# A change to a kernel

A Trainium2 kernel in raw Bass. Each change is traced through the code before it is run; then its result is given, and at the end why.

## The inputs

From the reference program:

~~~python
kernel_name = 'mk_xattn_seq_d2_seqx_r8_a694d0'
~~~

The reference program's inputs, by name, type and shape:

~~~text
x: float32 [16, 256, 128]
ctx_1024: float32 [16, 1601, 128]
mask_BxSxS_ik0: int32 [16, 256, 256]
mask_BxSxS2_if1: int32 [16, 256, 1601]
L0_xattn_sa_wq: float32 [128, 128]
L0_xattn_sa_bq: float32 [128]
L0_xattn_sa_wk: float32 [128, 128]
L0_xattn_sa_bk: float32 [128]
L0_xattn_sa_wv: float32 [128, 128]
L0_xattn_sa_bv: float32 [128]
L0_xattn_sa_wo: float32 [128, 128]
L0_xattn_sa_bo: float32 [128]
L0_xattn_ca_wq: float32 [128, 128]
L0_xattn_ca_bq: float32 [128]
L0_xattn_ca_wk: float32 [128, 128]
L0_xattn_ca_bk: float32 [128]
L0_xattn_ca_wv: float32 [128, 128]
L0_xattn_ca_bv: float32 [128]
L0_xattn_ca_wo: float32 [128, 128]
L0_xattn_ca_bo: float32 [128]
L0_xattn_ln1_g: float32 [128]
L0_xattn_ln1_b: float32 [128]
L0_xattn_ln2_g: float32 [128]
L0_xattn_ln2_b: float32 [128]
L0_xattn_ln3_g: float32 [128]
L0_xattn_ln3_b: float32 [128]
L0_xattn_router_w: float32 [128, 8]
L0_xattn_router_b: float32 [8]
L0_xattn_e_w1: float32 [8, 128, 512]
L0_xattn_e_b1: float32 [8, 512]
L0_xattn_e_w2: float32 [8, 512, 128]
L0_xattn_e_b2: float32 [8, 128]
L1_xattn_norm1_w: float32 [128]
L1_xattn_norm2_w: float32 [128]
L1_xattn_norm3_w: float32 [128]
L1_xattn_sa_wq: float32 [128, 128]
L1_xattn_sa_wk: float32 [128, 128]
L1_xattn_sa_wv: float32 [128, 128]
L1_xattn_sa_wo: float32 [128, 128]
L1_xattn_ca_wq: float32 [128, 128]
L1_xattn_ca_wk: float32 [128, 128]
L1_xattn_ca_wv: float32 [128, 128]
L1_xattn_ca_wo: float32 [128, 128]
L1_xattn_gate_w: float32 [8, 128]
L1_xattn_exp_w1: float32 [8, 512, 128]
L1_xattn_exp_w2: float32 [8, 128, 512]
L1_xattn_sh_w1: float32 [512, 128]
L1_xattn_sh_w2: float32 [128, 512]
~~~

## The kernel

This version passes the check below.

~~~python
from contextlib import ExitStack
import numpy as np
import concourse.bass as bass
from concourse import mybir
F32 = mybir.dt.float32
F32R = mybir.dt.float32r
BF16 = mybir.dt.bfloat16
I32 = mybir.dt.int32
U32 = mybir.dt.uint32
ALU = mybir.AluOpType
ACT = mybir.ActivationFunctionType
AX = mybir.AxisListType.X
B, S, D, SK = 16, 256, 128, 1601
H, HD = 16, 8
P = 128
QT = S // P
HG = 4
NG = H // HG
GR = HG * HD
QROWS = 3 * GR
MROW = QROWS
KROWS = QROWS + 1
VW = HD + 1
VCOLS = H * VW
VPAD = 32 - VW
CHUNK = 402
E0, E1, FF, TOPK = 8, 8, 512, 2
NF = FF // P
EPS = 1e-5
BIG = 2.0 ** 100
SCALE = float(1.0 / np.sqrt(np.float32(HD)))
LOOPS = B // 2
def spans(n, step):
    return [(a, min(step, n - a)) for a in range(0, n, step)]
class Counter:
    def __init__(self, ctx, nc, name, step=1):
        self.sem, self.step, self.value = ctx.enter_context(nc.semaphore(name)), step, 0
    def after(self, instruction):
        instruction.then_inc(self.sem, self.step)
        self.value += self.step
        return (self, self.value)
class Ring:
    def __init__(self, buffers):
        self.buffers = buffers
        self.restart()
    def restart(self):
        self.free = [(n, None) for n in range(len(self.buffers))]
    def take(self):
        slot, mark = self.free.pop(0)
        return slot, self.buffers[slot], mark
    def release(self, slot, mark):
        self.free.append((slot, mark))
def until_free(ring):
    while not ring.free:
        yield 0.4
def alternate(*streams):
    now = [0.0] * len(streams)
    live = list(range(len(streams)))
    while live:
        k = min(live, key=lambda n: now[n])
        try:
            now[k] += next(streams[k])
        except StopIteration:
            live.remove(k)
            continue
        yield now[k]
def build(nc, t, out):
    with ExitStack() as ctx:
        program(ctx, nc, t, out)
def program(ctx, nc, t, out):
    pe, dve, act, pool, sp = nc.tensor, nc.vector, nc.scalar, nc.gpsimd, nc.sync
    def sb(name, shape, dtype=F32):
        return ctx.enter_context(nc.sbuf_tensor(name, shape, dtype))
    ident = sb("ident", [P, P])
    ident_b = sb("ident_b", [P, P], BF16)
    head_sel = sb("head_sel", [QROWS, HG])
    iota = sb("iota", [P, E0])
    causal_q = sb("causal_q", [P, QT, S], BF16)
    causal_k = sb("causal_k", [P, QT, S], BF16)
    w_split = sb("w_split", [P, 2, 3, NG, QROWS])
    w_key = sb("w_key", [P, 2, D])
    w_val = sb("w_val", [P, 2, 2, VCOLS])
    w_out = sb("w_out", [P, 2, 2, D])
    b_q = sb("b_q", [QROWS, 2, 3, NG])
    b_k = sb("b_k", [P, 2])
    b_val = sb("b_val", [P, 2, 2, VCOLS])
    rows = sb("rows", [P, 13, D])
    router = sb("router", [P, 2, E0])
    router_b = sb("router_b", [P, E0])
    b_hid = sb("b_hid", [P, E0, NF])
    b_eo = sb("b_eo", [E0, D])
    halves = sb("halves", [P, 2])
    ctxT = sb("ctxT", [P, SK])
    k_hi = sb("k_hi", [P, SK], F32R)
    k_lo = sb("k_lo", [P, SK], F32R)
    mask_int = sb("mask_int", [P, 7 * S], I32)
    probs = Ring([sb(f"probs{n}", [P, HG, S]) for n in range(2)])
    hidden = Ring([sb(f"hidden{n}", [P, NF, S]) for n in range(1)])
    q_diag = Ring([sb(f"q_diag{n}", [KROWS, HG, S], F32R) for n in range(3)])
    experts = Ring([sb(f"expert{n}", [P, 2, FF]) for n in range(2)])
    neg_max_row = Ring([sb(f"neg_max_row{n}", [HG, S], F32R) for n in range(3)])
    junk = sb("junk", [P, 512], BF16)
    cross_bias = Ring([(sb("mask_bias_q", [P, QT, SK], BF16), sb("mask_bias_k", [P, 13, S], BF16))])
    scores = Ring([ctx.enter_context(nc.psum_tensor(f"scores{n}", [P, HG, S], F32)) for n in range(2)])
    small = Ring([ctx.enter_context(nc.psum_tensor(f"small{n}", [P, 512], F32)) for n in range(3)])
    sums = Ring([ctx.enter_context(nc.psum_tensor(f"sums{n}", [P, 512], F32)) for n in range(1)])
    c_pe, c_dve, c_act, c_pool = (Counter(ctx, nc, n) for n in ("c_pe", "c_dve", "c_act", "c_pool"))
    counters = [c_pe, c_dve, c_act, c_pool]
    def dma_counter(name):
        c = Counter(ctx, nc, name, 16)
        counters.append(c)
        return c
    c_ctx, c_kdup, c_mask, c_setup = map(dma_counter, ("c_ctx", "c_kdup", "c_mask", "c_setup"))
    c_expert = [dma_counter(f"c_expert{n}") for n in range(len(experts.buffers))]
    c_maxrow = [dma_counter(f"c_maxrow{n}") for n in range(len(q_diag.buffers))]
    reached = {}
    def wait(engine, *marks):
        for mark in marks:
            if mark is None:
                continue
            counter, value = mark
            key = (id(engine), id(counter))
            if reached.get(key, 0) < value:
                engine.wait_ge(counter.sem, value)
                reached[key] = value
    w_loads = [(ident, "ident"), (head_sel, "head_sel"), (iota, "iota"), (w_split, "w_split"), (w_key, "w_key"), (w_val, "w_val"),
               (w_out, "w_out"), (b_q, "b_q"), (b_k, "b_k"), (b_val, "b_val"), (rows, "rows"),
               (router, "router"), (router_b, "router_b"), (b_hid, "b_hid"), (b_eo, "b_eo"), (halves, "halves")]
    for tile, name in w_loads:
        loaded = c_setup.after(sp.dma_start(tile[:], t[name]))
    for n, name in enumerate(("causal_q", "causal_k")):
        loaded = c_setup.after(sp.dma_start(probs.buffers[n][:, 0:QT, :], t[name]))
    wait(dve, loaded)
    c_dve.after(dve.tensor_copy(causal_q[:], probs.buffers[0][:, 0:QT, :]))
    c_dve.after(dve.tensor_copy(causal_k[:], probs.buffers[1][:, 0:QT, :]))
    c_dve.after(dve.tensor_copy(ident_b[:], ident[:]))
    class Stream:
        def __init__(self, n):
            self.n = n
            self.x = sb(f"x{n}", [P, QT, D])
            self.xT = sb(f"xT{n}", [P, S])
            self.q = sb(f"q{n}", [QROWS, NG, S], F32R)
            self.ks = sb(f"ks{n}", [KROWS, NG, S], F32R)
            self.vs = sb(f"vs{n}", [P, QT * VCOLS + VPAD])
            self.kc = sb(f"kc{n}", [KROWS, NG, SK], F32R)
            self.vc = sb(f"vc{n}", [P, 13 * VCOLS + VPAD])
            self.o = sb(f"o{n}", [P, NG, S])
            self.tmp = sb(f"tmp{n}", [P, QT, D])
            self.tmpT = sb(f"tmpT{n}", [P, S])
            self.chunk_max = sb(f"chunk_max{n}", [P, QT * HG, 4])
            self.neg_max = sb(f"neg_max{n}", [P, QT * HG])
            self.stats = sb(f"stats{n}", [P, QT, 6])
            self.mean_var = sb(f"mean_var{n}", [P, QT, 2])
            self.rstd = sb(f"rstd{n}", [P, QT])
            self.rden = sb(f"rden{n}", [P, QT, H])
            self.lg = sb(f"lg{n}", [P, QT, E0])
            self.top = sb(f"top{n}", [P, QT, 8])
            self.idx = sb(f"idx{n}", [P, QT, 8], U32)
            self.idxf = sb(f"idxf{n}", [P, QT, 8])
            self.gate = sb(f"gate{n}", [P, QT, 4])
            self.pick = sb(f"pick{n}", [P, QT, E0])
            self.comb = sb(f"comb{n}", [P, QT, E0 + 1])
            self.mself_q = sb(f"mself_q{n}", [P, QT, S], BF16)
            self.mself_k = sb(f"mself_k{n}", [P, QT, S], BF16)
            self.c_x = dma_counter(f"c_x{n}")
            self.c_kc = dma_counter(f"c_kc{n}")
            self.c_out = dma_counter(f"c_out{n}")
        def restart(self):
            self.xT_read = self.ks_read = self.vs_read = self.kc_read = self.vc_read = self.q_read = None
            self.neg_max_read = self.o_read = self.tmp_read = self.tmpT_read = self.comb_read = None
            self.group = {}
    streams = [Stream(0), Stream(1)]
    for st in streams:
        c_dve.after(dve.memset(st.ks[MROW:KROWS].bitcast(F32), 1.0))
        c_dve.after(dve.memset(st.kc[MROW:KROWS].bitcast(F32), 1.0))
        c_dve.after(dve.memset(st.vs[:], 0.0))
        c_dve.after(dve.memset(st.vc[:], 0.0))
    nc.all_engine_barrier()
    for c in counters:
        sp.sem_clear(c.sem)
        c.value = 0
    nc.all_engine_barrier()
    reached.clear()
    for ring in (probs, hidden, q_diag, experts, neg_max_row, scores, small, sums, cross_bias):
        ring.restart()
    def transpose_state(st, source, ready):
        slot, ps, free = small.take()
        wait(pe, ready, free)
        for qt in range(QT):
            last = pe.transpose(ps[:, qt * P:(qt + 1) * P], source[:, qt, :], ident[:])
        st.tmp_read = turned = c_pe.after(last)
        wait(act, turned, st.xT_read)
        st.xT_ready = c_act.after(act.activation(st.xT[:], ps[:, 0:S], ACT.Copy))
        small.release(slot, st.xT_ready)
    def inverse_root(st, ready):
        wait(pool, ready)
        return c_pool.after(pool.tensor_tensor(st.rstd[:], st.mean_var[:, :, 1], halves[:], ALU.pow))
    def layer_norm(st, ready, gain, bias):
        wait(dve, ready)
        for qt in range(QT):
            done = c_dve.after(dve.bn_stats(st.stats[:, qt, :], st.x[:, qt, :]))
        wait(dve, done)
        for qt in range(QT):
            done = c_dve.after(dve.bn_aggr(st.mean_var[:, qt, :], st.stats[:, qt, :]))
        wait(dve, done)
        done = c_dve.after(dve.tensor_scalar(st.mean_var[:, :, 1], st.mean_var[:, :, 1], EPS, None, ALU.add))
        rooted = inverse_root(st, done)
        wait(dve, rooted)
        for qt in range(QT):
            done = c_dve.after(dve.tensor_scalar(st.x[:, qt, :], st.x[:, qt, :], st.mean_var[:, qt, 0:1],
                                                 st.rstd[:, qt:qt + 1], ALU.subtract, ALU.mult))
        wait(dve, done)
        done = c_dve.after(dve.tensor_tensor(st.x[:], st.x[:], wide(rows[:, gain, :], QT), ALU.mult))
        wait(dve, done)
        return c_dve.after(dve.tensor_tensor(st.x[:], st.x[:], wide(rows[:, bias, :], QT), ALU.add))
    def wide(ap, n):
        return ap.unsqueeze(1).to_broadcast([ap.shape[0], n, ap.shape[1]])
    def rms_norm(st, ready, gain):
        wait(dve, ready, st.tmp_read)
        for qt in range(QT):
            done = c_dve.after(dve.tensor_tensor_reduce(st.tmp[:, qt, :], st.x[:, qt, :], st.x[:, qt, :], 1.0 / D,
                                                        EPS, ALU.mult, ALU.add, st.mean_var[:, qt, 1:2]))
        rooted = inverse_root(st, done)
        wait(dve, rooted)
        for qt in range(QT):
            done = c_dve.after(dve.scalar_tensor_tensor(
                out=st.tmp[:, qt, :], in0=st.x[:, qt, :], scalar=st.rstd[:, qt:qt + 1], in1=rows[:, gain, :],
                op0=ALU.mult, op1=ALU.mult))
        return done
    def project_split(st, weight, bias, dest, lo_rows, dest_free):
        slot, ps, free = scores.take()
        wait(pe, st.xT_ready, free)
        for g in range(NG):
            last = pe.matmul(ps[0:QROWS, g, :], weight[:, g, :], st.xT[:], start=True, stop=True)
        st.xT_read = projected = c_pe.after(last)
        wait(dve, projected, *dest_free)
        for g in range(NG):
            high = c_dve.after(dve.tensor_scalar(dest[0:QROWS, g, :], ps[0:QROWS, g, :], bias[:, g:g + 1], None,
                                                 ALU.add))
        a, b = lo_rows
        wait(dve, high)
        for g in range(NG):
            done = c_dve.after(dve.scalar_tensor_tensor(
                out=dest[a:b, g, :], in0=ps[a:b, g, :], scalar=bias[a:b, g:g + 1],
                in1=dest[a:b, g, :].bitcast(F32), op0=ALU.add, op1=ALU.subtract))
        scores.release(slot, done)
        return done
    def self_values(st, layer):
        slot, ps, free = small.take()
        wait(pe, st.xT_ready, free)
        for kt in range(QT):
            last = pe.matmul(ps[:, kt * VCOLS:(kt + 1) * VCOLS], st.xT[:, kt * P:(kt + 1) * P],
                             w_val[:, layer, 0, :], start=True, stop=True)
        st.xT_read = made = c_pe.after(last)
        wait(dve, made, st.vs_read)
        n = QT * VCOLS
        done = c_dve.after(dve.tensor_tensor(st.vs[:, 0:n].rearrange("p (k v) -> p k v", k=QT),
                                             ps[:, 0:n].rearrange("p (k v) -> p k v", k=QT),
                                             wide(b_val[:, layer, 0, :], QT), ALU.add))
        small.release(slot, done)
        return done
    def maxima(st, g, keys, keys_ready, n_keys, mask, mask_ready):
        yield from until_free(q_diag)
        slot, qd, free = q_diag.take()
        wait(pool, st.q_ready, free)
        for j in range(HG):
            built = c_pool.after(pool.tensor_scalar(qd[0:QROWS, j, :], st.q[:, g, :].bitcast(F32),
                                                    head_sel[:, j:j + 1], 1.0, ALU.mult, ALU.mult))
        if g == NG - 1:
            st.q_read = built
        wait(pe, built, keys_ready)
        wait(dve, mask_ready, st.neg_max_read)
        parts = [(min(k0, max(n_keys - CHUNK, 0)), min(CHUNK, n_keys)) for k0, _ in spans(n_keys, CHUNK)]
        yield 1.0
        for qt in range(QT):
            for j in range(HG):
                for c, (k0, kn) in enumerate(parts):
                    pslot, ps, pfree = small.take()
                    wait(pe, pfree)
                    made = c_pe.after(pe.matmul(ps[:, 0:kn], qd[0:QROWS, j, qt * P:(qt + 1) * P],
                                                keys[0:QROWS, g, k0:k0 + kn], start=True, stop=True))
                    wait(dve, made)
                    result = st.chunk_max[:, qt * HG + j, c:c + 1]
                    if mask is None:
                        done = dve.tensor_reduce(result, ps[:, 0:kn], AX, ALU.max)
                    else:
                        done = dve.tensor_tensor_reduce(ps[:, 0:kn], ps[:, 0:kn], mask[:, qt, k0:k0 + kn], 1.0,
                                                        -3e38, ALU.add, ALU.max, result)
                    done = c_dve.after(done)
                    small.release(pslot, done)
                    yield 0.45 * kn / CHUNK
        wait(dve, done)
        negated = c_dve.after(dve.tensor_reduce(st.neg_max[:], st.chunk_max[:, :, 0:len(parts)], AX, ALU.max,
                                                negate=True))
        yield 0.5
        pslot, ps, pfree = small.take()
        wait(pe, negated, pfree)
        for qt in range(QT):
            last = pe.transpose(ps[0:HG, qt * P:(qt + 1) * P], st.neg_max[:, qt * HG:(qt + 1) * HG], ident[:])
        st.neg_max_read = turned = c_pe.after(last)
        rslot, row, rfree = neg_max_row.take()
        wait(act, turned, rfree)
        copied = c_act.after(act.activation(row[:], ps[0:HG, 0:S], ACT.Copy))
        small.release(pslot, copied)
        wait(act, copied)
        placed = c_maxrow[slot].after(act.dma_start(qd[MROW:KROWS, :, :].bitcast(F32), row[:].bitcast(F32)))
        neg_max_row.release(rslot, placed)
        st.group[g] = (slot, qd, placed)
        yield 2.0
    def exponentials(st, g, keys, n_keys, values, values_ready, mask):
        slot, qd, placed = st.group[g]
        yield from until_free(sums)
        oslot, acc, ofree = sums.take()
        parts = spans(n_keys, P)
        waiting = []
        def weigh():
            kt, kn, pslot, pr, expd = waiting.pop(0)
            wait(pe, expd)
            if kt == 0:
                wait(pe, ofree, values_ready)
            for j in range(HG):
                v0 = kt * VCOLS + (g * HG + j) * VW
                last = pe.matmul(acc[32 * j:32 * j + 32, 0:S], values[0:kn, v0:v0 + 32], pr[0:kn, j, :],
                                 start=kt == 0, stop=kt == len(parts) - 1)
            st.summed = c_pe.after(last)
            probs.release(pslot, st.summed)
        for kt, (k0, kn) in enumerate(parts):
            sslot, ps, sfree = scores.take()
            wait(pe, placed, sfree)
            for half in range(2):
                pair = slice(2 * half, 2 * half + 2)
                last = pe.matmul(ps[0:kn, pair, :], keys[:, g, k0:k0 + kn], qd[:, pair, :], start=True,
                                 stop=mask is None)
                if mask is not None:
                    last = pe.matmul(ps[0:kn, pair, :], ident_b[0:kn, 0:kn], wide(mask[0:kn, kt, :], 2),
                                     start=False, stop=True)
            st.keys_read = made = c_pe.after(last)
            pslot, pr, pfree = probs.take()
            wait(act, made, pfree)
            expd = c_act.after(act.activation(pr[0:kn], ps[0:kn], ACT.Exp, scale=SCALE))
            scores.release(sslot, expd)
            waiting.append((kt, kn, pslot, pr, expd))
            if len(waiting) > 1:
                weigh()
            yield 1.0
        q_diag.release(slot, st.keys_read)
        weigh()
        wait(act, st.summed, st.o_read)
        st.o_ready = c_act.after(act.activation(st.o[:, g, :], acc[:, 0:S], ACT.Copy))
        sums.release(oslot, st.o_ready)
        yield 0.5
    def attention(st, layer, cross, keys, keys_ready, n_keys, values, values_ready, mask_q, mask_k, mask_ready,
                  bias_row, residual_ready):
        wait(pool, residual_ready)
        st.x_ready = c_pool.after(pool.tensor_tensor(st.x[:], st.x[:], wide(rows[:, bias_row, :], QT), ALU.add))
        yield from maxima(st, 0, keys, keys_ready, n_keys, mask_q, mask_ready)
        wait(pe, mask_ready)
        for g in range(NG):
            steps = [exponentials(st, g, keys, n_keys, values, values_ready, mask_k)]
            if g + 1 < NG:
                steps.append(maxima(st, g + 1, keys, keys_ready, n_keys, mask_q, mask_ready))
            before = 0.0
            for now in alternate(*steps):
                yield max(now - before, 0.0)
                before = max(now, before)
        st.values_read = st.summed
        for qt in range(QT):
            slot, ps, free = small.take()
            wait(pe, st.o_ready, free)
            for g in range(NG):
                last = pe.transpose(ps[:, g * P:(g + 1) * P], st.o[:, g, qt * P:(qt + 1) * P], ident[:])
            st.o_read = turned = c_pe.after(last)
            by_head = ps[:].rearrange("p (h c) -> p h c", h=H)
            wait(dve, turned, st.tmp_read)
            inverted = c_dve.after(dve.reciprocal(st.rden[:, qt, :], by_head[:, :, HD]))
            wait(dve, inverted)
            done = c_dve.after(dve.tensor_tensor(
                st.tmp[:, qt, :].rearrange("p (h c) -> p h c", h=H), by_head[:, :, 0:HD],
                st.rden[:, qt, :].unsqueeze(2).to_broadcast([P, H, HD]), ALU.mult))
            small.release(slot, done)
        yield 2.0
        slot, ps, free = small.take()
        wait(pe, done, free)
        for qt in range(QT):
            last = pe.transpose(ps[:, qt * P:(qt + 1) * P], st.tmp[:, qt, :], ident[:])
        st.tmp_read = turned = c_pe.after(last)
        wait(act, turned, st.tmpT_read)
        copied = c_act.after(act.activation(st.tmpT[:], ps[:, 0:S], ACT.Copy))
        small.release(slot, copied)
        yield 1.5
        slot, ps, free = small.take()
        wait(pe, copied, free)
        for qt in range(QT):
            last = pe.matmul(ps[:, qt * D:(qt + 1) * D], st.tmpT[:, qt * P:(qt + 1) * P],
                             w_out[:, layer, int(cross), :], start=True, stop=True)
        st.tmpT_read = made = c_pe.after(last)
        wait(dve, made, st.x_ready)
        st.x_ready = c_dve.after(dve.tensor_tensor(st.x[:].rearrange("p a d -> p (a d)"), ps[:, 0:QT * D],
                                                   st.x[:].rearrange("p a d -> p (a d)"), ALU.add))
        small.release(slot, st.x_ready)
        yield 1.5
    def self_attention(st, layer, mask_q, mask_k, mask_ready, bias_row, residual_ready):
        k_done = project_split(st, w_split[:, layer, 1], b_q[:, layer, 1, :], st.ks, (GR, 2 * GR), [st.ks_read])
        yield 2.0
        st.q_ready = project_split(st, w_split[:, layer, 0], b_q[:, layer, 0, :], st.q, (2 * GR, 3 * GR),
                                   [st.q_read])
        v_done = self_values(st, layer)
        yield 2.5
        yield from attention(st, layer, False, st.ks, k_done, S, st.vs, v_done, mask_q, mask_k, mask_ready,
                             bias_row, residual_ready)
        st.ks_read = st.keys_read
        st.vs_read = st.values_read
    def cross_attention(st, layer, mask_q, mask_k, mask_ready, bias_row, residual_ready):
        st.q_ready = project_split(st, w_split[:, layer, 2], b_q[:, layer, 2, :], st.q, (2 * GR, 3 * GR),
                                   [st.q_read])
        yield 2.5
        yield from attention(st, layer, True, st.kc, st.kc_ready, SK, st.vc, st.vc_ready, mask_q, mask_k,
                             mask_ready, bias_row, residual_ready)
        st.kc_read = st.keys_read
        st.vc_read = st.values_read
    def context(st, layer, batch):
        wait(sp, shared["ctx_read"])
        loaded = c_ctx.after(sp.dma_start(ctxT[:], t["ctxT"][bass.ds(batch, 1)].rearrange("a p n -> (a p) n")))
        yield 4.0
        for k0, kn in spans(SK, CHUNK):
            slot, ps, free = small.take()
            wait(pe, loaded, free)
            made = c_pe.after(pe.matmul(ps[:, 0:kn], w_key[:, layer, :], ctxT[:, k0:k0 + kn], start=True,
                                        stop=True))
            wait(dve, made, shared["staged_read"])
            high = c_dve.after(dve.tensor_scalar(k_hi[:, k0:k0 + kn], ps[:, 0:kn], b_k[:, layer:layer + 1], None,
                                                 ALU.add))
            wait(dve, high)
            low = c_dve.after(dve.scalar_tensor_tensor(
                out=k_lo[:, k0:k0 + kn], in0=ps[:, 0:kn], scalar=b_k[:, layer:layer + 1],
                in1=k_hi[:, k0:k0 + kn].bitcast(F32), op0=ALU.add, op1=ALU.subtract))
            small.release(slot, low)
            yield 1.2
        wait(sp, low, st.kc_read)
        for g in range(NG):
            for part, source in enumerate((k_hi, k_lo, k_hi)):
                st.kc_ready = st.c_kc.after(sp.dma_start(st.kc[part * GR:(part + 1) * GR, g, :].bitcast(F32),
                                                         source[g * GR:(g + 1) * GR, :].bitcast(F32)))
        shared["staged_read"] = st.kc_ready
        tiles = spans(SK, P)
        for first in range(0, len(tiles), 3):
            some = tiles[first:first + 3]
            kn = some[0][1]
            slot, ps, free = small.take()
            wait(pe, loaded, free)
            for n, (k0, _) in enumerate(some):
                last = pe.matmul(ps[0:kn, n * VCOLS:(n + 1) * VCOLS], ctxT[:, k0:k0 + kn], w_val[:, layer, 1, :],
                                 start=True, stop=True)
            shared["ctx_read"] = made = c_pe.after(last)
            wait(dve, made, st.vc_read)
            w = len(some)
            st.vc_ready = c_dve.after(dve.tensor_tensor(
                st.vc[0:kn, first * VCOLS:(first + w) * VCOLS].rearrange("p (k v) -> p k v", k=w),
                ps[0:kn, 0:w * VCOLS].rearrange("p (k v) -> p k v", k=w),
                wide(b_val[0:kn, layer, 1, :], w), ALU.add))
            small.release(slot, st.vc_ready)
            yield 0.7
    def mask_bias(st, source, dest, dest_free):
        k, n = dest.shape[0], dest.shape[1] * dest.shape[2]
        view = mask_int[0:k, 0:n].rearrange("p (a b) -> p a b", a=dest.shape[1])
        wait(sp, shared["mask_read"])
        loaded = c_mask.after(sp.dma_start(view, source))
        wait(pool, loaded, dest_free)
        shared["mask_read"] = done = c_pool.after(pool.tensor_scalar(dest, view, 0, -BIG, ALU.is_equal, ALU.mult))
        return done
    def self_masks(st, batch):
        b = bass.ds(batch, 1)
        mask_bias(st, t["mself"][b].rearrange("a (q p) k -> (a p) q k", p=P), st.mself_q[:], None)
        yield 3.0
        st.mself_ready = mask_bias(st, t["mselfT"][b].rearrange("a (q p) k -> (a p) q k", p=P), st.mself_k[:],
                                   None)
        yield 3.0
    def cross_masks(st, batch):
        b = bass.ds(batch, 1)
        yield from until_free(cross_bias)
        _, (mask_bias_q, mask_bias_k), masks_read = cross_bias.take()
        st.cross_bias = mask_bias_q, mask_bias_k
        for qt in range(QT):
            mask_bias(st, t["mcross"][b, qt * P:(qt + 1) * P, :].rearrange("a p k -> p a k"),
                      mask_bias_q[:, qt:qt + 1, :], masks_read)
            yield 8.0
        full = SK // P
        for k0, kn in ((0, 6), (6, full - 6)):
            mask_bias(st, t["mcrossT"][b, k0 * P:(k0 + kn) * P, :].rearrange("a (q p) k -> (a p) q k", p=P),
                      mask_bias_k[:, k0:k0 + kn, :], None)
            yield 8.0
        st.mcross_ready = mask_bias(st, t["mcrossT"][b, full * P:SK, :].rearrange("a p k -> p a k"),
                                    mask_bias_k[0:SK - full * P, full:full + 1, :], None)
        yield 3.0
    def route(st, layer, ready):
        slot, ps, free = small.take()
        wait(pe, st.xT_ready, free)
        for qt in range(QT):
            last = pe.matmul(ps[:, qt * E0:(qt + 1) * E0], st.xT[:, qt * P:(qt + 1) * P], router[:, layer, :],
                             start=True, stop=True)
        made = c_pe.after(last)
        wait(dve, made)
        logits = ps[:, 0:QT * E0].rearrange("p (q e) -> p q e", q=QT)
        if layer == 0:
            done = c_dve.after(dve.tensor_tensor(st.lg[:], logits, wide(router_b[:], QT), ALU.add))
        else:
            done = c_dve.after(dve.tensor_copy(st.lg[:], logits))
        small.release(slot, done)
        if layer == 0:
            wait(dve, done)
            done = c_dve.after(dve.tensor_reduce(st.gate[:, :, 0], st.lg[:], AX, ALU.max))
            wait(dve, done)
            done = c_dve.after(dve.tensor_tensor(st.lg[:], st.lg[:],
                                                 st.gate[:, :, 0:1].to_broadcast([P, QT, E0]), ALU.subtract))
            wait(act, done)
            done = c_act.after(act.activation(st.lg[:], st.lg[:], ACT.Exp))
            wait(dve, done)
            done = c_dve.after(dve.tensor_reduce(st.gate[:, :, 0], st.lg[:], AX, ALU.add))
            wait(dve, done)
            done = c_dve.after(dve.reciprocal(st.gate[:, :, 1], st.gate[:, :, 0]))
            wait(dve, done)
            done = c_dve.after(dve.tensor_tensor(st.lg[:], st.lg[:],
                                                 st.gate[:, :, 1:2].to_broadcast([P, QT, E0]), ALU.mult))
        yield 3.0
        wait(dve, done)
        for qt in range(QT):
            done = c_dve.after(dve.max(st.top[:, qt, :], st.lg[:, qt, :]))
        wait(dve, done)
        for qt in range(QT):
            done = c_dve.after(dve.max_index(st.idx[:, qt, :], st.top[:, qt, :], st.lg[:, qt, :]))
        found = done
        done = c_dve.after(dve.tensor_tensor(st.gate[:, :, 2], st.top[:, :, 1], st.top[:, :, 0], ALU.subtract))
        wait(act, done)
        done = c_act.after(act.activation(st.gate[:, :, 2], st.gate[:, :, 2], ACT.Exp))
        wait(dve, found)
        turned = c_dve.after(dve.tensor_copy(st.idxf[:], st.idx[:]))
        wait(dve, done)
        done = c_dve.after(dve.tensor_scalar(st.gate[:, :, 3], st.gate[:, :, 2], 1.0, None, ALU.add))
        wait(dve, done)
        done = c_dve.after(dve.reciprocal(st.gate[:, :, 0], st.gate[:, :, 3]))
        wait(dve, done)
        if layer == 1:
            done = c_dve.after(dve.tensor_scalar(st.gate[:, :, 0], st.gate[:, :, 0], 0.5, None, ALU.mult))
            wait(dve, done)
        done = c_dve.after(dve.tensor_tensor(st.gate[:, :, 1], st.gate[:, :, 0], st.gate[:, :, 2], ALU.mult))
        wait(dve, done, turned, st.comb_read)
        for qt in range(QT):
            done = c_dve.after(dve.tensor_scalar(st.pick[:, qt, :], iota[:], st.idxf[:, qt, 0:1],
                                                 st.gate[:, qt, 0:1], ALU.is_equal, ALU.mult))
            done = c_dve.after(dve.tensor_scalar(st.comb[:, qt, 0:E0], iota[:], st.idxf[:, qt, 1:2],
                                                 st.gate[:, qt, 1:2], ALU.is_equal, ALU.mult))
        wait(dve, done)
        st.comb_ready = c_dve.after(dve.tensor_tensor(st.comb[:, :, 0:E0], st.comb[:, :, 0:E0], st.pick[:],
                                                      ALU.add))
        yield 3.0
    def experts_of(st, layer, residual_ready):
        count = E0 if layer == 0 else E1 + 1
        if layer == 0:
            slot, ps, free = small.take()
            wait(pe, st.comb_ready, free)
            for qt in range(QT):
                last = pe.transpose(ps[0:E0, qt * P:(qt + 1) * P], st.comb[:, qt, 0:E0], ident[:])
            st.comb_read = turned = c_pe.after(last)
            wait(act, turned, st.tmpT_read)
            copied = c_act.after(act.activation(st.tmpT[0:E0, :], ps[0:E0, 0:S], ACT.Copy))
            small.release(slot, copied)
            slot, ps, free = small.take()
            wait(pe, copied, free)
            for qt in range(QT):
                last = pe.matmul(ps[:, qt * D:(qt + 1) * D], st.tmpT[0:E0, qt * P:(qt + 1) * P], b_eo[:],
                                 start=True, stop=True)
            st.tmpT_read = made = c_pe.after(last)
            wait(dve, made, residual_ready)
            flat = st.x[:].rearrange("p a d -> p (a d)")
            residual_ready = c_dve.after(dve.tensor_tensor(flat, ps[:, 0:QT * D], flat, ALU.add))
            small.release(slot, residual_ready)
            yield 2.0
        pending = []
        def second(e, eslot, weights, hslot, hid, ready):
            slot, ps, free = small.take()
            wait(pe, ready, free)
            for qt in range(QT):
                for f in range(NF):
                    last = pe.matmul(ps[:, qt * D:(qt + 1) * D], hid[:, f, qt * P:(qt + 1) * P],
                                     weights[:, 1, f * D:(f + 1) * D], start=f == 0, stop=f == NF - 1)
            made = c_pe.after(last)
            hidden.release(hslot, made)
            experts.release(eslot, made)
            wait(dve, made, st.x_ready, residual_ready, st.comb_ready)
            for qt in range(QT):
                st.x_ready = c_dve.after(dve.scalar_tensor_tensor(
                    out=st.x[:, qt, :], in0=ps[:, qt * D:(qt + 1) * D], scalar=st.comb[:, qt, e:e + 1],
                    in1=st.x[:, qt, :], op0=ALU.mult, op1=ALU.add))
            small.release(slot, st.x_ready)
        for e in range(count):
            yield from until_free(experts)
            eslot, weights, wfree = experts.take()
            wait(sp, wfree)
            loaded = c_expert[eslot].after(sp.dma_start(
                weights[:].rearrange("p a n -> p (a n)"), t["experts"][layer * E0 + e]))
            yield from until_free(hidden)
            slot, ps, free = scores.take()
            wait(pe, loaded, st.xT_ready, free)
            for f in range(NF):
                last = pe.matmul(ps[:, f, :], weights[:, 0, f * P:(f + 1) * P], st.xT[:], start=True, stop=True)
            st.xT_read = made = c_pe.after(last)
            hslot, hid, hfree = hidden.take()
            wait(act, made, hfree)
            if layer == 0:
                for f in range(NF):
                    ready = c_act.after(act.activation(hid[:, f, :], ps[:, f, :], ACT.Gelu,
                                                       bias=b_hid[:, e, f:f + 1]))
            else:
                ready = c_act.after(act.activation(hid[:], ps[:], ACT.Tanh, scale=0.5))
                wait(dve, ready)
                ready = c_dve.after(dve.scalar_tensor_tensor(
                    out=hid[:].rearrange("p a b -> p (a b)"), in0=hid[:].rearrange("p a b -> p (a b)"), scalar=1.0,
                    in1=ps[:].rearrange("p a b -> p (a b)"), op0=ALU.add, op1=ALU.mult))
            scores.release(slot, ready)
            yield 2.0
            second(e, eslot, weights, hslot, hid, ready)
            yield 2.0
        st.comb_read = st.x_ready
    def batch_steps(st, batch):
        st.restart()
        flat = st.x
        loaded = st.c_x.after(sp.dma_start(
            flat[:], t["x"][bass.ds(batch, 1)].rearrange("a (q p) d -> (a p) q d", p=P)))
        prepared = context(st, 0, batch)
        yield next(prepared)
        transpose_state(st, st.x, loaded)
        first = self_attention(st, 0, causal_q, causal_k, None, 0, st.xT_ready)
        yield from blend(first, prepared)
        st.x_ready = layer_norm(st, st.x_ready, 4, 5)
        yield 3.0
        transpose_state(st, st.x, st.x_ready)
        yield from cross_attention(st, 0, None, None, None, 1, st.xT_ready)
        later = [context(st, 1, batch), self_masks(st, batch)]
        if st.n == 0:
            later.append(cross_masks(st, batch))
        st.x_ready = layer_norm(st, st.x_ready, 6, 7)
        yield 3.0
        transpose_state(st, st.x, st.x_ready)
        yield 1.0
        yield from route(st, 0, st.x_ready)
        yield from blend(experts_of(st, 0, st.x_ready), *later[:1])
        st.x_ready = layer_norm(st, st.x_ready, 8, 9)
        yield 3.0
        done = rms_norm(st, st.x_ready, 10)
        yield 2.0
        transpose_state(st, st.tmp, done)
        yield from blend(*later[1:])
        yield from self_attention(st, 1, st.mself_q, st.mself_k, st.mself_ready, 2, done)
        done = rms_norm(st, st.x_ready, 11)
        yield 2.0
        transpose_state(st, st.tmp, done)
        if st.n == 1:
            yield from cross_masks(st, batch)
        yield from cross_attention(st, 1, *st.cross_bias, st.mcross_ready, 3, done)
        cross_bias.release(0, st.keys_read)
        done = rms_norm(st, st.x_ready, 12)
        yield 2.0
        transpose_state(st, st.tmp, done)
        yield 1.0
        yield from route(st, 1, done)
        wait(dve, st.comb_read)
        st.comb_ready = c_dve.after(dve.memset(st.comb[:, :, E1:E1 + 1], 0.5))
        yield from experts_of(st, 1, st.x_ready)
        wait(sp, st.x_ready)
        stored = st.c_out.after(sp.dma_start(
            out[bass.ds(batch, 1)].rearrange("a (q p) d -> (a p) q d", p=P), st.x[:]))
        wait(sp, stored)
    def blend(*steps):
        before = 0.0
        for now in alternate(*steps):
            yield max(now - before, 0.0)
            before = max(now, before)
    with nc.Fori(0, LOOPS) as i:
        shared = {"ctx_read": None, "staged_read": None, "mask_read": None}
        a, b = batch_steps(streams[0], i * 2), batch_steps(streams[1], i * 2 + 1)
        def later(steps, delay):
            yield delay
            yield from steps
        for _ in alternate(a, later(b, OFFSET)):
            pass
        nc.all_engine_barrier()
        for c in counters:
            sp.sem_clear(c.sem)
        nc.all_engine_barrier()
OFFSET = 40.0
def kernel(**inputs):
    import concourse.bacc as bacc
    from concourse.bass_utils import run_bass_kernel_spmd
    a = {k: np.asarray(v) for k, v in inputs.items()}
    f32 = np.float32
    def layer(n):
        return lambda name: a[f"L{n}_xattn_{name}"]
    l0, l1 = layer(0), layer(1)
    zero = np.zeros(D, f32)
    def values(w):
        padded = np.zeros((D, H, VW), f32)
        padded[:, :, :HD] = w.reshape(D, H, HD)
        return padded.reshape(D, VCOLS)
    def value_bias(b):
        padded = np.ones((H, VW), f32)
        padded[:, :HD] = b.reshape(H, HD)
        return np.broadcast_to(padded.reshape(1, VCOLS), (P, VCOLS))
    def thrice(w):
        return np.repeat(w.reshape(D, NG, 1, GR), 3, axis=2).reshape(D, NG, QROWS)
    def row_bias(b):
        return np.tile(b.reshape(NG, GR).T, (3, 1))
    tri = np.tril(np.ones((S, S), bool))
    causal = np.where(tri, f32(0), f32(-BIG)).astype(f32)
    def tiles(m):
        return m.reshape(QT, P, S).transpose(1, 0, 2)
    def expert(w1, w2):
        return np.concatenate([w1, w2.reshape(NF, P, D).transpose(1, 0, 2).reshape(P, NF * D)], axis=1)
    w1s = [l0("e_w1")[e] for e in range(E0)] + [l1("exp_w1")[e].T for e in range(E1)] + [l1("sh_w1").T]
    w2s = [l0("e_w2")[e] for e in range(E0)] + [l1("exp_w2")[e].T for e in range(E1)] + [l1("sh_w2").T]
    arrays = {
        "x": a["x"],
        "ctxT": a["ctx_1024"].transpose(0, 2, 1),
        "mself": a["mask_BxSxS_ik0"],
        "mselfT": a["mask_BxSxS_ik0"].transpose(0, 2, 1),
        "mcross": a["mask_BxSxS2_if1"],
        "mcrossT": a["mask_BxSxS2_if1"].transpose(0, 2, 1),
        "ident": np.eye(P, dtype=f32),
        "head_sel": np.tile(np.kron(np.eye(HG, dtype=f32), np.ones((HD, 1), f32)), (3, 1)),
        "iota": np.broadcast_to(np.arange(E0, dtype=f32), (P, E0)),
        "causal_q": tiles(causal),
        "causal_k": tiles(causal.T),
        "w_split": np.stack([
            np.stack([thrice(l0("sa_wq")), thrice(l0("sa_wk")), thrice(l0("ca_wq"))]),
            np.stack([thrice(l1("sa_wq").T), thrice(l1("sa_wk").T), thrice(l1("ca_wq").T)]),
        ]).transpose(2, 0, 1, 3, 4),
        "w_key": np.stack([l0("ca_wk"), l1("ca_wk").T], axis=1),
        "w_val": np.stack([np.stack([values(l0("sa_wv")), values(l0("ca_wv"))]),
                           np.stack([values(l1("sa_wv").T), values(l1("ca_wv").T)])]).transpose(2, 0, 1, 3),
        "w_out": np.stack([np.stack([l0("sa_wo"), l0("ca_wo")]),
                           np.stack([l1("sa_wo").T, l1("ca_wo").T])]).transpose(2, 0, 1, 3),
        "b_q": np.stack([np.stack([row_bias(l0("sa_bq")), row_bias(l0("sa_bk")), row_bias(l0("ca_bq"))]),
                         np.stack([row_bias(zero)] * 3)]).transpose(2, 0, 1, 3),
        "b_k": np.stack([l0("ca_bk"), zero], axis=1),
        "b_val": np.stack([np.stack([value_bias(l0("sa_bv")), value_bias(l0("ca_bv"))]),
                           np.stack([value_bias(zero)] * 2)]).transpose(2, 0, 1, 3),
        "rows": np.broadcast_to(np.stack([
            l0("sa_bo"), l0("ca_bo"), zero, zero, l0("ln1_g"), l0("ln1_b"), l0("ln2_g"), l0("ln2_b"), l0("ln3_g"),
            l0("ln3_b"), l1("norm1_w"), l1("norm2_w"), l1("norm3_w")]), (P, 13, D)),
        "router": np.stack([l0("router_w"), l1("gate_w").T], axis=1),
        "router_b": np.broadcast_to(l0("router_b"), (P, E0)),
        "b_hid": l0("e_b1").reshape(E0, NF, P).transpose(2, 0, 1),
        "b_eo": l0("e_b2"),
        "halves": np.full((P, 2), -0.5, f32),
        "experts": np.stack([expert(w1, w2) for w1, w2 in zip(w1s, w2s)]),
    }
    arrays = {k: np.ascontiguousarray(v) for k, v in arrays.items()}
    nc = bacc.Bacc("TRN2", target_bir_lowering=False, num_devices=1)
    t = {k: nc.dram_tensor(f"in_{k}", v.shape, mybir.dt.from_np(v.dtype), kind="ExternalInput").ap()
         for k, v in arrays.items()}
    out = nc.dram_tensor("out_x", (B, S, D), F32, kind="ExternalOutput").ap()
    build(nc, t, out)
    r = run_bass_kernel_spmd(nc, [{f"in_{k}": v for k, v in arrays.items()}], core_ids=[0])
    return r.results[0]["out_x"]
~~~

## The check

Each version is built for the chip and then run in the instruction-level simulator with its race detector on. The run must end, and the outputs must be finite and agree with the reference within bounds. A version can fail by a data race, a semaphore race, a deadlock, NaN or inf, wrong values, a read of memory that it has not written, or a refusal by the build. The simulator fills memory that was never written with NaN and refuses most reads of bytes that still belong to an earlier tile. The race detector takes semaphore waits and drains, with what follows from them, as order. Queue order serves between TensorE's matmuls and transposes, except in the row-tile case below; on another engine it does not order a compute instruction's write after an earlier compute instruction's read, whatever the distance. It also counts as data races, when nothing orders them, two engines on one PSUM bank and 32-partition quadrant, reads included; two matmuls from different row tiles of one tiling mode into one bank and quadrant; and two Pool instructions in which different Q7 cores both read or both write the same 16 partitions, the cores being counted from each operand's start partition. A wait on an engine's compute instruction covers its earlier compute instructions. Most reads of SBUF or PSUM bytes last written under another tensor's name are refused, padding included.

## Change 1, to the kernel above

~~~diff
--- before.py
+++ after.py
@@ -29,7 +29,7 @@
 EPS = 1e-5
 BIG = 2.0 ** 100
 SCALE = float(1.0 / np.sqrt(np.float32(HD)))
-LOOPS = B // 2
+PAIRS = B // 2
 def spans(n, step):
     return [(a, min(step, n - a)) for a in range(0, n, step)]
 class Counter:
@@ -64,6 +64,14 @@
             live.remove(k)
             continue
         yield now[k]
+def blend(*steps):
+    before = 0.0
+    for now in alternate(*steps):
+        yield max(now - before, 0.0)
+        before = max(now, before)
+def chain(*steps):
+    for one in steps:
+        yield from one
 def build(nc, t, out):
     with ExitStack() as ctx:
         program(ctx, nc, t, out)
@@ -100,7 +108,8 @@
     experts = Ring([sb(f"expert{n}", [P, 2, FF]) for n in range(2)])
     neg_max_row = Ring([sb(f"neg_max_row{n}", [HG, S], F32R) for n in range(3)])
     junk = sb("junk", [P, 512], BF16)
-    cross_bias = Ring([(sb("mask_bias_q", [P, QT, SK], BF16), sb("mask_bias_k", [P, 13, S], BF16))])
+    mask_bias_q, mask_bias_k = sb("mask_bias_q", [P, QT, SK], BF16), sb("mask_bias_k", [P, 13, S], BF16)
+    cross_bias = Ring([(mask_bias_q, mask_bias_k)])
     scores = Ring([ctx.enter_context(nc.psum_tensor(f"scores{n}", [P, HG, S], F32)) for n in range(2)])
     small = Ring([ctx.enter_context(nc.psum_tensor(f"small{n}", [P, 512], F32)) for n in range(3)])
     sums = Ring([ctx.enter_context(nc.psum_tensor(f"sums{n}", [P, 512], F32)) for n in range(1)])
@@ -168,6 +177,8 @@
         def restart(self):
             self.xT_read = self.ks_read = self.vs_read = self.kc_read = self.vc_read = self.q_read = None
             self.neg_max_read = self.o_read = self.tmp_read = self.tmpT_read = self.comb_read = None
+            self.x_ready = self.xT_ready = self.comb_ready = self.kc_ready = self.vc_ready = None
+            self.mself_ready = self.mcross_ready = self.mself_read = None
             self.group = {}
     streams = [Stream(0), Stream(1)]
     for st in streams:
@@ -175,14 +186,20 @@
         c_dve.after(dve.memset(st.kc[MROW:KROWS].bitcast(F32), 1.0))
         c_dve.after(dve.memset(st.vs[:], 0.0))
         c_dve.after(dve.memset(st.vc[:], 0.0))
-    nc.all_engine_barrier()
-    for c in counters:
-        sp.sem_clear(c.sem)
-        c.value = 0
-    nc.all_engine_barrier()
-    reached.clear()
-    for ring in (probs, hidden, q_diag, experts, neg_max_row, scores, small, sums, cross_bias):
-        ring.restart()
+    shared = {}
+    def restart():
+        nc.all_engine_barrier()
+        for c in counters:
+            sp.sem_clear(c.sem)
+            c.value = 0
+        nc.all_engine_barrier()
+        reached.clear()
+        for ring in (probs, hidden, q_diag, experts, neg_max_row, scores, small, sums):
+            ring.restart()
+        for st in streams:
+            st.restart()
+        shared.update(ctx_read=None, staged_read=None, mask_read=None)
+    restart()
     def transpose_state(st, source, ready):
         slot, ps, free = small.take()
         wait(pe, ready, free)
@@ -359,10 +376,7 @@
             steps = [exponentials(st, g, keys, n_keys, values, values_ready, mask_k)]
             if g + 1 < NG:
                 steps.append(maxima(st, g + 1, keys, keys_ready, n_keys, mask_q, mask_ready))
-            before = 0.0
-            for now in alternate(*steps):
-                yield max(now - before, 0.0)
-                before = max(now, before)
+            yield from blend(*steps)
         st.values_read = st.summed
         for qt in range(QT):
             slot, ps, free = small.take()
@@ -465,21 +479,19 @@
         view = mask_int[0:k, 0:n].rearrange("p (a b) -> p a b", a=dest.shape[1])
         wait(sp, shared["mask_read"])
         loaded = c_mask.after(sp.dma_start(view, source))
-        wait(pool, loaded, dest_free)
-        shared["mask_read"] = done = c_pool.after(pool.tensor_scalar(dest, view, 0, -BIG, ALU.is_equal, ALU.mult))
+        wait(dve, loaded, dest_free)
+        shared["mask_read"] = done = c_dve.after(dve.tensor_scalar(dest, view, 0, -BIG, ALU.is_equal, ALU.mult))
         return done
-    def self_masks(st, batch):
+    def masks(st, batch):
         b = bass.ds(batch, 1)
-        mask_bias(st, t["mself"][b].rearrange("a (q p) k -> (a p) q k", p=P), st.mself_q[:], None)
+        mask_bias(st, t["mself"][b].rearrange("a (q p) k -> (a p) q k", p=P), st.mself_q[:],
+                  st.mself_read)
         yield 3.0
         st.mself_ready = mask_bias(st, t["mselfT"][b].rearrange("a (q p) k -> (a p) q k", p=P), st.mself_k[:],
                                    None)
         yield 3.0
-    def cross_masks(st, batch):
-        b = bass.ds(batch, 1)
         yield from until_free(cross_bias)
-        _, (mask_bias_q, mask_bias_k), masks_read = cross_bias.take()
-        st.cross_bias = mask_bias_q, mask_bias_k
+        _, _, masks_read = cross_bias.take()
         for qt in range(QT):
             mask_bias(st, t["mcross"][b, qt * P:(qt + 1) * P, :].rearrange("a p k -> p a k"),
                       mask_bias_q[:, qt:qt + 1, :], masks_read)
@@ -621,42 +633,35 @@
             second(e, eslot, weights, hslot, hid, ready)
             yield 2.0
         st.comb_read = st.x_ready
-    def batch_steps(st, batch):
-        st.restart()
-        flat = st.x
-        loaded = st.c_x.after(sp.dma_start(
-            flat[:], t["x"][bass.ds(batch, 1)].rearrange("a (q p) d -> (a p) q d", p=P)))
-        prepared = context(st, 0, batch)
-        yield next(prepared)
+    def first_layer(st, batch, prepare_context):
+        b = bass.ds(batch, 1)
+        loaded = st.c_x.after(sp.dma_start(st.x[:], t["x"][b].rearrange("a (q p) d -> (a p) q d", p=P)))
         transpose_state(st, st.x, loaded)
-        first = self_attention(st, 0, causal_q, causal_k, None, 0, st.xT_ready)
-        yield from blend(first, prepared)
+        steps = [self_attention(st, 0, causal_q, causal_k, None, 0, st.xT_ready)]
+        if prepare_context:
+            steps.append(context(st, 0, batch))
+        yield from blend(*steps)
         st.x_ready = layer_norm(st, st.x_ready, 4, 5)
         yield 3.0
         transpose_state(st, st.x, st.x_ready)
         yield from cross_attention(st, 0, None, None, None, 1, st.xT_ready)
-        later = [context(st, 1, batch), self_masks(st, batch)]
-        if st.n == 0:
-            later.append(cross_masks(st, batch))
         st.x_ready = layer_norm(st, st.x_ready, 6, 7)
         yield 3.0
         transpose_state(st, st.x, st.x_ready)
         yield 1.0
         yield from route(st, 0, st.x_ready)
-        yield from blend(experts_of(st, 0, st.x_ready), *later[:1])
+        yield from blend(experts_of(st, 0, st.x_ready), context(st, 1, batch), masks(st, batch))
+    def second_layer(st, batch, next_batch):
         st.x_ready = layer_norm(st, st.x_ready, 8, 9)
         yield 3.0
         done = rms_norm(st, st.x_ready, 10)
         yield 2.0
         transpose_state(st, st.tmp, done)
-        yield from blend(*later[1:])
         yield from self_attention(st, 1, st.mself_q, st.mself_k, st.mself_ready, 2, done)
         done = rms_norm(st, st.x_ready, 11)
         yield 2.0
         transpose_state(st, st.tmp, done)
-        if st.n == 1:
-            yield from cross_masks(st, batch)
-        yield from cross_attention(st, 1, *st.cross_bias, st.mcross_ready, 3, done)
+        yield from cross_attention(st, 1, mask_bias_q, mask_bias_k, st.mcross_ready, 3, done)
         cross_bias.release(0, st.keys_read)
         done = rms_norm(st, st.x_ready, 12)
         yield 2.0
@@ -665,29 +670,25 @@
         yield from route(st, 1, done)
         wait(dve, st.comb_read)
         st.comb_ready = c_dve.after(dve.memset(st.comb[:, :, E1:E1 + 1], 0.5))
-        yield from experts_of(st, 1, st.x_ready)
+        steps = [experts_of(st, 1, st.x_ready)]
+        if next_batch is not None:
+            steps.append(context(st, 0, next_batch))
+        yield from blend(*steps)
         wait(sp, st.x_ready)
         stored = st.c_out.after(sp.dma_start(
             out[bass.ds(batch, 1)].rearrange("a (q p) d -> (a p) q d", p=P), st.x[:]))
         wait(sp, stored)
-    def blend(*steps):
-        before = 0.0
-        for now in alternate(*steps):
-            yield max(now - before, 0.0)
-            before = max(now, before)
-    with nc.Fori(0, LOOPS) as i:
-        shared = {"ctx_read": None, "staged_read": None, "mask_read": None}
-        a, b = batch_steps(streams[0], i * 2), batch_steps(streams[1], i * 2 + 1)
-        def later(steps, delay):
-            yield delay
-            yield from steps
-        for _ in alternate(a, later(b, OFFSET)):
+    def issue(*steps):
+        for _ in alternate(*steps):
             pass
-        nc.all_engine_barrier()
-        for c in counters:
-            sp.sem_clear(c.sem)
-        nc.all_engine_barrier()
-OFFSET = 40.0
+    odd, even = streams
+    issue(first_layer(even, 0, True), context(odd, 0, 1))
+    restart()
+    with nc.Fori(0, PAIRS - 1) as i:
+        issue(chain(first_layer(odd, i * 2 + 1, False), second_layer(odd, i * 2 + 1, i * 2 + 3)),
+              chain(second_layer(even, i * 2, i * 2 + 2), first_layer(even, i * 2 + 2, False)))
+        restart()
+    issue(chain(first_layer(odd, B - 1, False), second_layer(odd, B - 1, None)), second_layer(even, B - 2, None))
 def kernel(**inputs):
     import concourse.bacc as bacc
     from concourse.bass_utils import run_bass_kernel_spmd
~~~

### Trace

1. The diff, hunk by hunk.
 - `LOOPS` becomes `PAIRS`. `blend` moves to module level and `chain` is added.
 - `mask_bias_q` and `mask_bias_k` become plain names. The `cross_bias` ring still holds the one pair.
 - `Stream.restart` now also clears `x_ready`, `xT_ready`, `comb_ready`, `kc_ready`, `vc_ready`, the mask marks and `mself_read`.
 - The barrier, clear and barrier become `restart()`. It resets every ring except `cross_bias`, both streams, and `shared`.
 - `attention` uses `blend`.
 - `mask_bias` moves from Pool to DVE and its mark from `c_pool` to `c_dve`.
 - `self_masks` and `cross_masks` merge into `masks`.
 - `batch_steps` splits into `first_layer` and `second_layer`. The second can run `context(st, 0, next_batch)` beside layer 1's experts.
 - The loop becomes a prologue, `PAIRS - 1` = 7 trips and an epilogue. `OFFSET` goes.

2. Batch coverage. The prologue does batch 0's first layer and prepares batch 1's context. Trip i=0 does batch 1 entirely, batch 0's second layer and batch 2's first layer, and prepares batch 3's context. Trip 3 does 7, the second layer of 6 and the first layer of 8, and prepares 9. Trip 6 does 13, 12's second layer and 14's first layer, and prepares 15. The epilogue finishes 15 and 14. All 16 outputs are written and no index passes 15.

3. `cross_bias` is not restarted: can its held state differ between trips? The prologue's `masks(even)` takes the only slot and leaves the ring empty. In a trip, odd's `masks` can take the slot only after even's `cross_bias.release(0, st.keys_read)`. Even's later `masks` takes the slot only after odd's release. The trip ends empty, as it began. Both release marks are made and used within one epoch. `until_free` yields 0.4, so the Python scheduling advances. This closes.

4. `st.mself_read` is None and nothing sets it. Can `masks(even)` overwrite `mself_q` or `mself_k` while they are read? In a trip, even's second layer reads `mself_q` on DVE and `mself_k` on PE, and its next first layer writes both on DVE. Between them DVE waits its own later marks and later PE marks, for example `wait(dve, projected, *dest_free)` in cross attention. A wait on a compute instruction covers the earlier compute instructions of that engine. For odd, the barrier separates the two uses. Closed.

5. `mask_bias` on DVE: the source is int32 SBUF `mask_int`, the output bf16 SBUF, with immediates 0 and -2^100. `tensor_scalar` takes these operands on DVE, and `mask_int` is guarded by `wait(sp, shared["mask_read"])`. Two `masks` generators cannot both be past the cross ring, and each `mask_bias` call sets its mark before yielding, so the buffer is safe even when calls interleave. Closed.

6. `context` is different, because it yields while it holds shared buffers. Its first lines are `wait(sp, shared["ctx_read"])` and `loaded = c_ctx.after(sp.dma_start(ctxT[:], ...))`, then `yield 4.0`. `shared["ctx_read"]` is assigned only in the value loop, after the key chunks and the `kc` DMAs. There is one `ctxT`, one `k_hi` and one `k_lo`. Do two contexts now overlap in the generated program?

7. The prologue by hand: `issue(first_layer(even, 0, True), context(odd, 0, 1))`, clocks [0, 0].
 - Stream 0 runs: the x DMA, `transpose_state`, then the inner `blend` of self attention and `context(even, 0, 0)`. Inner clocks are [0, 0], so self attention goes first: it issues the K projection and yields 2.0. Outer clocks are [2, 0].
 - Stream 1 runs: `context(odd, 0, 1)`. `ctx_read` is None from `shared.update(ctx_read=None, ...)`, so no wait is emitted. SP issues batch 1 into `ctxT`, with `loaded` = (c_ctx, 16). It yields 4.0 and the outer clocks are [2, 4].
 - Stream 0 runs: inner clocks are [2, 0], so `context(even, 0, 0)` starts. `ctx_read` is still None and no wait is emitted. SP issues batch 0 into the same `ctxT`, with `loaded` = (c_ctx, 32).

8. Does anything order these two DMAs? Both are on SP, and no wait on `c_ctx` lies between them on SP. The Trainium skill's DMA page says that two DMAs through the same engine or queue are not ordered in their writes; only waiting on the first one's completion semaphore orders them. Both write all 128 × 1601 elements of `ctxT`. This is an unordered write against write.

9. The readers suffer too. Odd's key matmuls wait only for c_ctx ≥ 16 (or 32, if PE has already waited that far for even). They read `ctxT` for batch 1 while batch 0's load may be landing, and no wait keeps even's load behind odd's matmuls. Furthermore, both DMAs are in flight on one semaphore, so ≥ 16 can be reached by a mixture of their increments. That is a semaphore race on top, met at the wait after the second DMA is issued.

10. Would values survive a lucky order? No. `ctxT` holds one batch, while both contexts read it for different ones. `k_hi` and `k_lo` are likewise shared: `staged_read` is set only after a context's six `kc` DMAs, so the interleaved chunks of the two contexts mix. The values would also be wrong.

11. Was this prevented before the change? The two streams were separated by `later(b, OFFSET)` with 40.0, so stream 0's first context could finish issuing and set `ctx_read` before stream 1's first began. The removed offset is what kept them apart there. In the new loop the same exposure exists: `context(odd, 1, ...)` runs beside odd's layer 0 experts, and `context(even, 0, next)` beside even's layer 1 experts, at similar clock times. Its exact overlap is not needed for the verdict.

12. The restart: the last context of an epoch ends in `kc` DMAs whose `kc_ready` may have no waiter before `sp.sem_clear`. In the prologue, `context(even, 1, 0)` issues six, and even's layer 1 cross attention comes only after `restart()`. The printed code has no wait on that `c_kc` before the clear. Whether `all_engine_barrier` covers DMA completions is not shown. This is a possible semaphore race, but later.

13. Weighing: the earliest fault is in the first microseconds, when the second `ctxT` DMA is issued with nothing ordering it after the first. It holds on every schedule, since the instruction stream is fixed by `alternate`. The ambiguous `c_ctx` wait, the mixed `k_hi`/`k_lo` and the clear of `c_kc` follow it. The forecast is a data race on `ctxT`, with a semaphore race as the nearest alternative.

Verdict before the run: it fails with a data race (chance of passing: 3 in 100).

### Result

The version failed with a data race.

~~~text
RaceCondition: Single-core race (core 0)
WRITE(ctxT) without proper synchronization with prior op WRITE(ctxT) that updates c_ctx to 16, but this WRITE only waited on c_ctx >= 0. Both are SDMA packets (numbered per (queue, engine) ring, over the whole run, in the order their producers registered them): prior is packets on HWDGE queue of SP (qSPDynamicHW) engines 0,1,2,3,4,5,6,7,8,9,10,11,12,13,14,15 (#19 on engine 0); current is packets on HWDGE queue of SP (qSPDynamicHW) engines 0,1,2,3,4,5,6,7,8,9,10,11,12,13,14,15 (#20 on engine 0): same ring (engine 0), but no packet from #19 up to (not including) #20 carries DMB or WB, and a bit  [cut]
Prior Instruction I-141 :  SP DMACopy out=[dt.float32@ctxT_set:[[1601, 128], [1, 1601]]] in=[dt.float32@in_ctxT_set+204928:[[1601, 128], [1, 1601]]] queue=qSPDynamicHW mode=Copy oob_is_err=True cce_op=AluOpType.bypass single_packet=False ant_dge_precooked=True  update:S[c_ctx]+=16
Current Instruction I-142 :  SP DMACopy out=[dt.float32@ctxT_set:[[1601, 128], [1, 1601]]] in=[dt.float32@in_ctxT_set:[[1601, 128], [1, 1601]]] queue=qSPDynamicHW mode=Copy oob_is_err=True cce_op=AluOpType.bypass single_packet=False ant_dge_precooked=True  update:S[c_ctx]+=16
~~~

## Trying a fix

Step 7 found it: I-141 is odd's load of batch 1 (offset 204928), raising `c_ctx` to 16; I-142 is even's, with no wait. The message is cut. Contexts must exclude each other until their last value matmul. The patch also adds waits for step 12's unwaited `c_kc` before the clear.

~~~diff
--- before.py
+++ after.py
@@ -111,4 +111,5 @@
     mask_bias_q, mask_bias_k = sb("mask_bias_q", [P, QT, SK], BF16), sb("mask_bias_k", [P, 13, S], BF16)
     cross_bias = Ring([(mask_bias_q, mask_bias_k)])
+    staging = Ring([(ctxT, k_hi, k_lo)])
     scores = Ring([ctx.enter_context(nc.psum_tensor(f"scores{n}", [P, HG, S], F32)) for n in range(2)])
     small = Ring([ctx.enter_context(nc.psum_tensor(f"small{n}", [P, 512], F32)) for n in range(3)])
@@ -189,4 +190,6 @@
     shared = {}
     def restart():
+        for c in counters:
+            wait(sp, (c, c.value))
         nc.all_engine_barrier()
         for c in counters:
@@ -434,4 +437,6 @@
         st.vc_read = st.values_read
     def context(st, layer, batch):
+        yield from until_free(staging)
+        staging.take()
         wait(sp, shared["ctx_read"])
         loaded = c_ctx.after(sp.dma_start(ctxT[:], t["ctxT"][bass.ds(batch, 1)].rearrange("a p n -> (a p) n")))
@@ -475,4 +480,5 @@
             small.release(slot, st.vc_ready)
             yield 0.7
+        staging.release(0, None)
     def mask_bias(st, source, dest, dest_free):
         k, n = dest.shape[0], dest.shape[1] * dest.shape[2]
~~~

One context at a time now holds `ctxT`, `k_hi` and `k_lo`; its successor starts with final `ctx_read` and `staged_read` marks. A holder never waits for another ring, so `until_free` ends. SP waits for every counter before each clear, which closes the `kc` DMAs carried across `restart()`. Every wait names an earlier traced mark. The remaining risk is an unseen hazard from the new order, such as the masks now on DVE. Chance of passing: 83 in 100.

The patched version passed the check.

The pass confirms the `staging` hold and the waits in `restart()` together; neither was run on a chip. The hold cures the fault and keeps the new loop. It gives up running two contexts at once, which one `ctxT` cannot carry. The waits on engine counters go beyond the unwaited `kc` DMAs, and no run showed that those DMAs fault.

## Why change 1 failed

The deciding rule is in the Trainium skill's DMA page: the same queue does not order two writes; a wait on the first one's completion semaphore does.

Before the change `later(b, OFFSET)` with 40.0 protected the first contexts: one costs 4 + 4 × 1.2 + 5 × 0.7 = 12.3 on its own clock.

A chip would be harmed: two batches share one buffer. Even if the loads land in order, odd's value matmuls come on PE after even's first key matmul, which waits for `c_ctx` ≥ 32, so they read batch 0 in place of batch 1 (not run).

The trace in hindsight. Steps 6 to 8 decided it and hold.

Step 10 is false in "after a context's six `kc` DMAs": `NG` = 16 / 4 = 4 groups times 3 sources gives 12. Step 12 repeats it with "issues six"; again 12. Step 12 is also false in "ends in `kc` DMAs": the value loop follows them in `context`, though it puts no wait on `c_kc`. None of this touches the verdict.

Step 12 left open what `all_engine_barrier` covers, which is not printed. The patched version makes SP wait for all counters before each clear, so its pass does not settle whether the barrier alone would do. It also bears out the verdicts of steps 3 to 5, whose lines it keeps, except that for odd in step 4 the added waits now stand beside the barrier.

To carry over. When a change removes a start offset or blends generators anew, check for each shared buffer that its read mark is recorded before any yield at which another generator can take the buffer. A mark still None emits no wait, and a shared DMA queue does not order two writes.
